# A change to a kernel

A Trainium2 kernel in raw Bass for eight cores. Each change is traced through the code before it is run; then its result is given, and at the end why.

## The inputs

From the reference program:

~~~python
kernel_name = 'mk_prb_d1_jaxref_1024_48b3e3'
def setup_inputs(seed: int = 0):
    np.random.seed(seed)
    _w = jnp.asarray
    def _L0_attn_setup():
        import jax, jax.numpy as jnp
        import numpy as np
        B, L, D, N = (2, 2048, 1024, 16)
        H = D // N
        THETA = 10000.0
        def apply_rope(x):
            l, h = (x.shape[-2], x.shape[-1])
            freqs = THETA ** (-jnp.arange(0, h, 2, dtype=jnp.float32) / h)
            ang = jnp.arange(l, dtype=jnp.float32)[:, None] * freqs
            cos, sin = (jnp.cos(ang), jnp.sin(ang))
            x_even = x[..., 0::2]
            x_odd = x[..., 1::2]
            out_even = cos * x_even - sin * x_odd
            out_odd = sin * x_even + cos * x_odd
            return jnp.stack((out_even, out_odd), axis=-1).reshape(x.shape)
        key = jax.random.key(seed)
        ks = jax.random.split(key, 9)
        s = 0.02
        return {'x': jax.random.normal(ks[0], (B, L, D), dtype=jnp.float32), 'Wq': jax.random.normal(ks[1], (D, D), dtype=jnp.float32) * s, 'bq': jax.random.normal(ks[2], (D,), dtype=jnp.float32) * s, 'Wk': jax.random.normal(ks[3], (D, D), dtype=jnp.float32) * s, 'bk': jax.random.normal(ks[4], (D,), dtype=jnp.float32) * s, 'Wv': jax.random.normal(ks[5], (D, D), dtype=jnp.float32) * s, 'bv': jax.random.normal(ks[6], (D,), dtype=jnp.float32) * s, 'Wo': jax.random.normal(ks[7], (D, D), dtype=jnp.float32) * s, 'bo': jax.random.normal(ks[8], (D,), dtype=jnp.float32) * s, 'scale': jnp.ones((1,), dtype=jnp.float32) * H ** (-0.5)}
    _L0_attn_in = _L0_attn_setup()
    def _L0_ffn_setup():
        import jax, jax.numpy as jnp
        import numpy as np
        THRESHOLD = 0.1
        key = jax.random.key(seed)
        k1, k2, k3 = jax.random.split(key, 3)
        B, S, D, E = (4, 4096, 1024, 8)
        inputs = jax.random.normal(k1, (B, S, D), dtype=jnp.float32)
        gate_w = jax.random.normal(k2, (D, E), dtype=jnp.float32) * 0.02
        gate_b = jnp.zeros((E,), dtype=jnp.float32)
        expert_w = jax.random.normal(k3, (E, D, D), dtype=jnp.float32) * 0.02
        expert_b = jnp.zeros((E, D), dtype=jnp.float32)
        return {'inputs': inputs, 'gate_w': gate_w, 'gate_b': gate_b, 'expert_w': expert_w, 'expert_b': expert_b}
    _L0_ffn_in = _L0_ffn_setup()
    _d = {
        "L0_attn_x": _L0_attn_in["x"],
        "L0_attn_Wq": _L0_attn_in["Wq"],
        "L0_attn_bq": _L0_attn_in["bq"],
        "L0_attn_Wk": _L0_attn_in["Wk"],
        "L0_attn_bk": _L0_attn_in["bk"],
        "L0_attn_Wv": _L0_attn_in["Wv"],
        "L0_attn_bv": _L0_attn_in["bv"],
        "L0_attn_Wo": _L0_attn_in["Wo"],
        "L0_attn_bo": _L0_attn_in["bo"],
        "L0_attn_scale": _L0_attn_in["scale"],
        "L0_ffn_gate_w": _L0_ffn_in["gate_w"],
        "L0_ffn_gate_b": _L0_ffn_in["gate_b"],
        "L0_ffn_expert_w": _L0_ffn_in["expert_w"],
        "L0_ffn_expert_b": _L0_ffn_in["expert_b"],
    }
    _x0 = _d["L0_attn_x"]
    _d["L0_attn_x"] = jax.random.normal(jax.random.fold_in(jax.random.key(seed), 1), (16, 2048, 1024), dtype=_x0.dtype)
    del _x0
    return _d
~~~

## The kernel

This version passes the check below. Parts that the changes do not touch are left out, as marked.

~~~python
import numpy as np
from contextlib import ExitStack
import concourse.bass as bass
import concourse.mybir as mybir
from concourse.bass_utils import run_bass_kernel_spmd
F32 = mybir.dt.float32
BF16 = mybir.dt.bfloat16
AF = mybir.ActivationFunctionType
ALU = mybir.AluOpType
AX = mybir.AxisListType
BC = 2
L = 2048
DM = 1024
NH = 16
HD = 64
NP = 8
NWIN = 4
NT = 16
NFC = 8
NQ = 4
VW = 129
NSLOT = 160
FILL = 12
LAG_T = 2
LAG_W = 6
WIN0 = (0, 2, 6, 12)
def slot_list():
    return [(dc, win, ds) for dc in range(NP) for win in range(NWIN) for ds in range(2 * win + 2)]
def tail_steps(s):
    out = []
    lag = LAG_W if s == 0 else NT
    for k in range(NT + lag):
        if k < NT:
            out.append(("moe", 1, 7, k))
        if s == 0 and 0 <= k - LAG_T < NT:
            out.append(("ln", 0, 0, k - LAG_T))
        if k == lag - 1 and s == 0:
            out.append(("bv", 1, 0, 0))
        if 0 <= k - lag < NT:
            out.append(("wo", 1, 8, k - lag))
    if s == 0:
        for tt in range(NT):
            out.append(("v0", 0, 0, tt))
        out.append(("bv", 0, 0, 0))
    for tt in range(NT):
        out.append(("wo", 0, 8, tt))
    return out
def group_numbers():
    num = {}
    for s in range(BC):
        for icol in range(2):
            for e in range(8):
                if (icol, e) != (1, 7):
                    for tt in range(NT):
                        num[(s, icol, e, tt)] = len(num)
        for kind, icol, e, tt in tail_steps(s):
            if kind in ("moe", "wo"):
                num[(s, icol, e, tt)] = len(num)
    return num
def build_program():
    nc = bass.Bass("TRN2", target_bir_lowering=False, detect_race_conditions=False,
                   dynamic_dma_scratch_size=8192)
    def din(name, shape):
        return nc.dram_tensor(name, list(shape), F32, kind="ExternalInput").ap()
    x_d = din("x", (BC, L, DM))
    wqk_d = din("wqk", (4, 128, 4096))
    wv_d = din("wv", (128, NFC * DM))
    wex_d = din("wex", (9, 2, 128, NFC * 512))
    gw_d = din("gw", (128, 64))
# ... lines 70 to 76 left out
    idn_d = din("idn", (128, 128))
# ... lines 78 to 80 left out
    out_d = nc.dram_tensor("out", [BC, L, DM], F32, kind="ExternalOutput").ap()
    part_d = nc.dram_tensor("part", [BC, L, 512], F32, kind="Internal").ap()
    rec_d = nc.dram_tensor("rec", [BC * NP, 2 * L], BF16, kind="Internal").ap()
    es = ExitStack()
    def sb(name, shape, dt):
        return es.enter_context(nc.sbuf_tensor("s_" + name, list(shape), dt))
    def sem(name):
        return es.enter_context(nc.semaphore(name))
    xnT = sb("xnT", (128, NFC * L), BF16)
    qo = sb("qo", (128, NP * L), BF16)
    kT = sb("kT", (128, NP * L), BF16)
    kTf = kT[:, :].bitcast(F32)
    vh = sb("vh", (128, NT * NP * VW), BF16)
    R1 = sb("R1", (128, 8192), F32)
# ... lines 95 to 98 left out
    W = [sb("w0", (128, 4096), BF16), sb("w1", (128, 4096), BF16)]
    Z = sb("Z", (128, 8192), BF16)
    rb = Z[:, 4096:6144]
    SM = Z[:, 6144:8192].bitcast(F32)
    XS = sb("XS", (128, 2048), F32)
    sqb = XS[:, :].bitcast(BF16)
    XT = sb("XT", (128, 2048), BF16)
# ... lines 106 to 109 left out
    idb = sb("idb", (128, 128), BF16)
    tri = sb("tri", (128, 256), BF16)
    gws = sb("gws", (128, 64), BF16)
# ... lines 113 to 121 left out
    st12 = sb("st12", (128, 24), F32)
    mvar = sb("mvar", (128, 4), F32)
    lr1 = sb("lr1", (128, 2), F32)
    lr2 = sb("lr2", (128, 2), F32)
    rstd = sb("rstd", (128, 2), F32)
    nmr = sb("nmr", (128, 2), F32)
# ... lines 128 to 137 left out
    RS = sb("RS", (128, 64), F32)
    RR = sb("RR", (128, 32), BF16)
    P = [es.enter_context(nc.psum_tensor("P%d" % i, [128, 512], F32)) for i in range(8)]
    OA, OB = P[6], P[7]
    AI = AF.Identity
    GN = group_numbers()
    SLOTS = slot_list()
    def pt(m, kp, h):
        o = ((m % 2) * 4 + kp * 2 + h) * 512
        return Z[:, o:o + 512]
    def done_in(m):
        return range(FILL * m // 8, FILL * (m + 1) // 8)
    s_cb = sem("cb")
    s_cf = sem("cf")
    s_ms = sem("ms")
    s_wv = sem("wv_")
    s_w = [sem("wl0"), sem("wl1")]
    s_cs = sem("cs")
    s_xl = [sem("xl0"), sem("xl1")]
    s_bn = sem("bn")
    s_ag = sem("ag")
    s_ep = sem("ep")
    s_va = sem("va")
    s_rs = sem("rs")
    s_nm = sem("nm")
    s_xn = sem("xn")
    s_tp = sem("tp")
    s_xt = sem("xt")
    s_vp = sem("vp")
    s_ve = sem("ve")
# ... lines 168 to 178 left out
    s_sp = sem("sp_")
# ... lines 180 to 194 left out
    s_sc = sem("sc")
    s_ex = sem("ex")
    s_mk = sem("mk")
    s_av = sem("av")
    s_ob = sem("ob")
    s_sm = sem("sm")
    s_sd = [sem("sd0"), sem("sd1")]
    s_rr = sem("rr")
    s_rd = sem("rd")
    s_rb = sem("rb_")
    s_on = sem("on")
    s_mo = sem("mo")
    s_ac = sem("ac")
    s_ax = [sem("ax%d" % i) for i in range(4)]
    s_ps = [sem("ps0"), sem("ps1")]
# ... lines 210 to 214 left out
    def half_no(s, t, qd, half):
        return ((s * 2 + t) * NQ + qd) * 2 + half
    def item_no(s, t, qd, win):
        return ((s * 2 + t) * NQ + qd) * NWIN + win
    def load_no(s, kind, icol, e):
        if kind == "qk":
            return s * 22 + e
        return s * 22 + (4 + icol * 8 + e if e < 8 else 21 - icol)
    def win_no(s, dc, win):
        return (s * NP + dc) * NWIN + win
    def tensor_program(t):
        def transposes(s, tt):
            n = s * NT + tt
            t.wait_ge(s_xn, n + 1)
            if n >= 2:
                t.wait_ge(s_xt, n - 1)
            bank = P[2 + tt % 2][:, :].bitcast(BF16)
            for fc in range(NFC):
                mm = t.transpose(bank[:, fc * 128:(fc + 1) * 128],
                                 XT[:, (tt % 2) * 1024 + fc * 128:(tt % 2) * 1024 + (fc + 1) * 128],
                                 idb[:, :])
            mm.then_inc(s_tp, 1)
        def v_group(s, half, tt):
            g = s * 32 + half * NT + tt
            if g >= 2:
                t.wait_ge(s_ve, g - 1)
            if half == 0 and tt == 0:
                t.wait_ge(s_wv, 16 * (s + 1))
            bank = P[4 + tt % 2]
            for fc in range(NFC):
                mm = t.matmul(bank[:, 0:512], xnT[:, fc * L + tt * 128: fc * L + (tt + 1) * 128],
                              Z[:, fc * DM + half * 512: fc * DM + half * 512 + 512],
                              start=(fc == 0), stop=(fc == NFC - 1))
            mm.then_inc(s_vp, 1)
        def gate(s, tt):
            if s > 0 and tt == 0:
                t.wait_ge(s_ob, win_no(s, 0, 0))
                t.wait_ge(s_sm, win_no(s, 0, 0))
            for fc in range(NFC):
                mm = t.matmul(P[7][:, tt * 8:(tt + 1) * 8],
                              xnT[:, fc * L + tt * 128: fc * L + (tt + 1) * 128],
                              gws[:, fc * 8:(fc + 1) * 8], start=(fc == 0), stop=(fc == NFC - 1))
            if tt == NT - 1:
                mm.then_inc(s_gl, 1)
        def stats(h):
            t.wait_ge(s_sq, h + 1)
            if h > 0:
                t.wait_ge(s_sr, h)
            o = (h % 2) * 2048
            for eo in range(2):
                for w2 in range(2):
                    mm = t.matmul(P[6][32 * w2:32 * w2 + 32, 0:512], e32[:, :],
                                  sqb[:, o + eo * 1024 + w2 * 512: o + eo * 1024 + w2 * 512 + 512],
                                  start=(eo == 0), stop=(eo == 1))
            mm.then_inc(s_sp, 1)
        def wait_weights(ld):
            t.wait_ge(s_w[ld % 2], 16 * (ld // 2 + 1))
# ... lines 272 to 294 left out
        def experts(s):
            for icol in range(2):
                for e in range(8):
                    if (icol, e) != (1, 7):
                        for tt in range(NT):
                            yield from group(s, icol, e, tt)
# ... lines 301 to 314 left out
        def values(s, m):
# ... lines 316 to 332 left out
            if last:
                mm.then_inc(s_av, 1)
        t.wait_ge(s_cb, 16 * 6)
        t.wait_ge(s_ms, 3)
        for s in range(BC):
            if s == 0:
                for k in range(NT + 1):
                    if k < NT:
                        transposes(0, k)
                    if k >= 1:
                        t.wait_ge(s_xt, k)
                        v_group(0, 0, k - 1)
                        gate(0, k - 1)
# ... lines 346 to 425 left out
    def vector_program(v):
        def moments(s, tt):
            n = s * NT + tt
            xs = XS[:, (tt % 2) * 1024:(tt % 2 + 1) * 1024]
            b = tt % 2
            v.wait_ge(s_xl[b], 16 * (n // 2 + 1))
            if n >= 2:
                v.wait_ge(s_nm, n - 1)
                v.wait_ge(s_rs, n - 1)
            v.bn_stats(st12[:, b * 12:b * 12 + 6], xs[:, 0:512])
            v.bn_stats(st12[:, b * 12 + 6:b * 12 + 12], xs[:, 512:1024]).then_inc(s_bn, 1)
            v.wait_ge(s_bn, n + 1)
            v.bn_aggr(mvar[:, b * 2:b * 2 + 2], st12[:, b * 12:b * 12 + 12]).then_inc(s_ag, 1)
            v.wait_ge(s_ag, n + 1)
            v.tensor_scalar(lr1[:, b:b + 1], mvar[:, b * 2 + 1:b * 2 + 2], 1e-5, None,
                            op0=ALU.add).then_inc(s_ep, 1)
            v.wait_ge(s_ep, n + 1)
            v.reciprocal(lr2[:, b:b + 1], lr1[:, b:b + 1]).then_inc(s_va, 1)
        def shift(s, tt):
            n = s * NT + tt
            b = tt % 2
            v.wait_ge(s_rs, n + 1)
            if n >= 2:
                v.wait_ge(s_xn, n - 1)
            v.tensor_scalar(nmr[:, b:b + 1], mvar[:, b * 2:b * 2 + 1], rstd[:, b:b + 1], -1.0,
                            op0=ALU.mult, op1=ALU.mult).then_inc(s_nm, 1)
        def stat_max(h):
            tq = h // 8 % 2
            col = tq * 8 + h % 8
            v.wait_ge(s_sp, h + 1)
            if h >= 16:
                v.wait_ge(s_m2, h // 16)
            v.reduce_max(stat[:, col:col + 1], P[6][0:64, 0:512], axis=AX.X).then_inc(s_sr, 1)
        def evict(s, icol, e, tt):
            g = GN[(s, icol, e, tt)]
            a = R1[:, tt * 512:(tt + 1) * 512]
            bank = P[g % 2]
            v.wait_ge(s_mo, g + 1)
            if e == 0:
                if tt % 4 == 0:
                    v.wait_ge(s_ax[tt // 4], 64 * (2 * s + icol + 1))
            elif e < 8 or icol == 1:
                v.wait_ge(s_ac, GN[(s, icol, e - 1, tt)] + 1)
            else:
                a = kTf[:, tt * 512:(tt + 1) * 512]
                if tt % 4 == 0:
                    v.wait_ge(s_pl[tt // 4], 64 * (s + 1))
            if e < 8:
                v.scalar_tensor_tensor(a, bank[:, 0:512], wcol[:, tt * 8 + e: tt * 8 + e + 1], a,
                                       op0=ALU.mult, op1=ALU.add).then_inc(s_ac, 1)
            else:
                v.tensor_tensor(a, a, bank[:, 0:512], op=ALU.add).then_inc(s_ac, 1)
        def sums(s, dc, win):
            w = win_no(s, dc, win)
            o = (w % 2) * 512
            v.wait_ge(s_av, w + 1)
            if w >= 2:
                v.wait_ge(s_sd[w % 2], 32 * (w // 2))
            v.tensor_copy(SM[64:65, o:o + 512], OA[64:65, 0:512])
            v.tensor_copy(SM[32:64, o:o + 512], OB[32:64, 0:512]).then_inc(s_sm, 1)
        def recip(s, dc):
            w = win_no(s, dc, 3)
            p = s * NP + dc
            v.wait_ge(s_sd[0], 32 * (w // 2 + 1))
            v.wait_ge(s_sd[1], 32 * (w // 2 + 1))
            if p > 0:
                v.wait_ge(s_rd, 16 * p)
            with nc.allow_low_precision(reason="reciprocal in f32 internally, one rounding"):
                v.reciprocal(RR[:, :], RS[:, (p % 2) * 32:(p % 2) * 32 + 32]).then_inc(s_rr, 1)
        def scale_out(s, dc):
            p = s * NP + dc
            v.wait_ge(s_rb, 32 * (p + 1))
            v.wait_ge(s_ob, win_no(s, dc, 3) + 1)
            o = qo[:, dc * L:(dc + 1) * L]
            v.tensor_tensor(o, o, rb, op=ALU.mult).then_inc(s_on, 1)
        def mask(s, m, kp):
            dc, win, ds = SLOTS[m]
            kc = ds * 2 + kp
            if kc >= 4 * win:
                off = (kc - 4 * win) * 128
                v.wait_ge(s_ex, 2 * (s * NSLOT + m) + kp + 1)
                o = ((m % 2) * 4 + kp * 2) * 512
                blk = Z[:, o:o + 1024].rearrange("p (h c) -> p h c", h=2)[:, :, off:off + 128]
                v.tensor_tensor(blk, blk, tri[:, :].rearrange("p (h c) -> p h c", h=2),
                                op=ALU.mult).then_inc(s_mk, 1)
        v.memset(ones[:, :], 1.0).then_inc(s_ms, 1)
        v.memset(aug[:, :], 1.0).then_inc(s_ms, 1)
        v.wait_ge(s_ms, 3)
        v.wait_ge(s_cf, 16 * 4)
        v.wait_ge(s_cb, 16 * 6)
        for s in range(BC):
            if s == 0:
                moments(0, 0)
                for tt in range(NT):
                    if tt + 1 < NT:
                        moments(0, tt + 1)
                    shift(0, tt)
            v.wait_ge(s_cs, 32 * (s + 1))
            for tq in range(2):
# ... lines 525 to 529 left out
                for qd in range(NQ):
                    bE = bqk[:, tq * 8 + qd * 2: tq * 8 + qd * 2 + 1]
                    bO = bqk[:, tq * 8 + qd * 2 + 1: tq * 8 + qd * 2 + 2]
                    for win in range(NWIN):
                        it = item_no(s, tq, qd, win)
                        E, O = P[(it % 2) * 2], P[(it % 2) * 2 + 1]
# ... lines 536 to 606 left out
            for m in range(NSLOT):
# ... lines 608 to 617 left out
                if dc > 0:
                    if WIN0[win] + ds == 3:
                        recip(s, dc - 1)
                    if WIN0[win] + ds == 6:
                        scale_out(s, dc - 1)
            sums(s, NP - 1, NWIN - 1)
            done = 0
            for kind, icol, e, tt in tail_steps(s):
                if kind == "moe":
                    evict(s, icol, e, tt)
                    if tt == 1:
                        recip(s, NP - 1)
                    if tt == 4:
                        scale_out(s, NP - 1)
                    if s == 0:
                        moments(1, tt)
                        if tt >= 1:
                            shift(1, tt - 1)
                        if tt == NT - 1:
                            shift(1, tt)
# ... lines 638 to 643 left out
    def scalar_program(sc):
        def normalise(s, tt):
            n = s * NT + tt
            b = tt % 2
            sc.wait_ge(s_va, n + 1)
            if n >= 2:
                sc.wait_ge(s_nm, n - 1)
            sc.activation(rstd[:, b:b + 1], lr2[:, b:b + 1], AF.Sqrt).then_inc(s_rs, 1)
            sc.wait_ge(s_nm, n + 1)
            if n >= 2:
                sc.wait_ge(s_tp, n - 1)
            sc.activation(XT[:, b * 1024:(b + 1) * 1024], XS[:, b * 1024:(b + 1) * 1024], AI,
                          bias=nmr[:, b:b + 1], scale=rstd[:, b:b + 1]).then_inc(s_xn, 1)
        def spread(s, tt):
            n = s * NT + tt
            sc.wait_ge(s_tp, n + 1)
            if s > 0:
                sc.wait_ge(s_mo, GN[(s - 1, 1, 7, tt)] + 1)
            sc.activation(xnT[:, :].rearrange("p (f l) -> p f l", f=NFC)[:, :, tt * 128:(tt + 1) * 128],
                          P[2 + tt % 2][:, :].bitcast(BF16).rearrange("p (f l) -> p f l", f=NFC),
                          AI).then_inc(s_xt, 1)
        def v_out(s, half, tt):
            sc.wait_ge(s_vp, s * 32 + half * NT + tt + 1)
            src = P[4 + tt % 2][:, :].rearrange("p (c h d) -> p c h d", c=4, h=2)
            o = (tt * NP + half * 4) * VW
            dst = vh[:, o:o + 4 * VW].rearrange("p (c w) -> p c w", c=4)
            sc.activation(dst[:, :, 0:64], src[:, :, 0, :], AI)
            sc.activation(dst[:, :, 65:129], src[:, :, 1, :], AI).then_inc(s_ve, 1)
        def out_rows(s, dc, win):
            w = win_no(s, dc, win)
            sl = slice(dc * L + win * 512, dc * L + (win + 1) * 512)
            sc.wait_ge(s_av, w + 1)
            sc.activation(qo[0:64, sl], OA[0:64, 0:512], AI)
            sc.activation(qo[64:128, sl], OB[64:128, 0:512], AI).then_inc(s_ob, 1)
        sc.wait_ge(s_ms, 3)
        for s in range(BC):
            if s == 0:
                for k in range(NT + 2):
                    if k < NT:
                        normalise(0, k)
                    if 1 <= k <= NT:
                        spread(0, k - 1)
                    if k >= 2:
                        v_out(0, 0, k - 2)
            for h in range(s * 16, s * 16 + 16):
                o = (h % 2) * 2048
                sc.wait_ge(s_ro, 2 * h + 2)
                if h >= 2:
                    sc.wait_ge(s_sp, h - 1)
                sc.activation(sqb[:, o:o + 1024], stg[:, o:o + 1024], AF.Square)
                sc.activation(sqb[:, o + 1024:o + 2048], stg[:, o + 1024:o + 2048],
# ... lines 695 to 719 left out
            if s == 0:
                for k in range(NT + 1):
                    if k < NT:
# ... lines 723 to 727 left out
    def pool_program(g):
        def load(ld, src):
            g.dma_start(out=W[ld % 2][:, :], in_=src).then_inc(s_w[ld % 2], 16)
        def load_expert(s, icol, e):
            load(load_no(s, "ex", icol, e), wex_d[e, icol])
        def send_sums(s, dc, win):
            w = win_no(s, dc, win)
            p = s * NP + dc
            o = (w % 2) * 512
            g.wait_ge(s_sm, w + 1)
            if w >= 8 and win == 0:
                g.wait_ge(s_rr, p - 1)
            for h, row in ((0, 64), (1, 63)):
                c = (p % 2) * 32 + h * 16 + win * 4
                g.dma_start(out=RS[:, c:c + 4],
                            in_=SM[row:row + 1, o:o + 512].rearrange("o (p j) -> o p j", j=4)
                            ).then_inc(s_sd[w % 2], 16)
        def send_recip(s, dc):
            p = s * NP + dc
            g.wait_ge(s_rr, p + 1)
            g.dma_start(out=rec_d[p].rearrange("(c p j) -> p c j", c=8, j=4),
                        in_=RR[:, :].rearrange("p (c j) -> p c j", j=4)).then_inc(s_rd, 16)
        def spread_recip(s, dc):
            p = s * NP + dc
            g.wait_ge(s_rd, 16 * (p + 1))
            if p > 0:
                g.wait_ge(s_on, p)
            for h in range(2):
                g.dma_start(out=rb[h * 64:h * 64 + 64, :],
                            in_=rec_d[p:p + 1, h * L:(h + 1) * L].to_broadcast([64, L])
                            ).then_inc(s_rb, 16)
        g.dma_start(out=idb[:, :], in_=idn_d).then_inc(s_cb, 16)
        g.dma_start(out=Z[:, :], in_=wv_d).then_inc(s_wv, 16)
        g.memset(vh[:, 64::VW], 1.0).then_inc(s_ms, 1)
        g.dma_start(out=gws[:, :], in_=gw_d).then_inc(s_cb, 16)
        load(0, wqk_d[0])
        load(1, wqk_d[1])
        for dst, src in ((tri, tri_d), (e32, e32_d), (bvz, bvz_d), (ebx, ebx_d)):
            g.dma_start(out=dst[:, :], in_=src).then_inc(s_cb, 16)
        for s in range(BC):
            for tq in range(2):
                for qd in range(NQ):
# ... lines 770 to 782 left out
                    if qd % 2 == 1:
                        g.wait_ge(s_po, item_no(s, tq, qd, NWIN - 1) + 1)
                        if tq == 0:
                            load(load_no(s, "qk", 0, 2 + qd // 2), wqk_d[2 + qd // 2])
                        else:
                            load_expert(s, 0, qd // 2)
            for m in range(NSLOT):
                dc, win, ds = SLOTS[m]
                if ds == 0 and m > 0:
                    pd, pw, _ = SLOTS[m - 1]
                    send_sums(s, pd, pw)
                if dc > 0:
                    if WIN0[win] + ds == 4:
                        send_recip(s, dc - 1)
                    if WIN0[win] + ds == 5:
                        spread_recip(s, dc - 1)
                for k in done_in(m):
                    if k % NT == NT - 1:
                        p = k // NT
                        g.wait_ge(s_mo, GN[(s, p // 8, p % 8, NT - 1)] + 1)
                        if p + 2 < 16:
                            load_expert(s, (p + 2) // 8, (p + 2) % 8)
                        else:
                            load_expert(s, 1, 8)
            send_sums(s, NP - 1, NWIN - 1)
            send_recip(s, NP - 1)
            spread_recip(s, NP - 1)
            if s == 0:
                g.wait_ge(s_on, NP)
                g.dma_start(out=Z[:, :], in_=wv_d).then_inc(s_wv, 16)
            g.wait_ge(s_mo, GN[(s, 1, 7, NT - 1)] + 1)
            load_expert(s, 0, 8)
            if s == 0:
                g.wait_ge(s_mo, GN[(s, 1, 8, NT - 1)] + 1)
                load(22, wqk_d[0])
                g.wait_ge(s_mo, GN[(s, 0, 8, NT - 1)] + 1)
                load(23, wqk_d[1])
    def sync_program(y):
        def x_load(s, tt):
            n = s * NT + tt
            if tt >= 2:
                y.wait_ge(s_xn, n - 1)
            elif s > 0:
                y.wait_ge(s_sp, 16 * s)
            y.dma_start(out=XS[:, (tt % 2) * 1024:(tt % 2 + 1) * 1024],
                        in_=x_d[s, tt * 128:(tt + 1) * 128, :]).then_inc(s_xl[tt % 2], 16)
        def tables():
            y.dma_start(out=Ct, in_=ct_d).then_inc(s_cs, 16)
            y.dma_start(out=St, in_=st_d).then_inc(s_cs, 16)
        def acc_load(s, icol, tt):
            y.dma_start(out=R1[:, tt * 512:(tt + 1) * 512],
                        in_=x_d[s, tt * 128:(tt + 1) * 128,
                                icol * 512:(icol + 1) * 512]).then_inc(s_ax[tt // 4], 16)
        for tt in range(NT):
            x_load(0, tt)
            if tt == 1:
                for dst, src in ((bqk, bqk_d), (gbt, gb_d), (eye, eye_d), (scl, scl_d)):
                    y.dma_start(out=dst[:, :], in_=src).then_inc(s_cf, 16)
            if tt == 10:
                tables()
        for s in range(BC):
# ... lines 844 to 863 left out
            for tt in range(NT + 1):
                if tt < NT:
                    y.wait_ge(s_ac, GN[(s, 0, 7, tt)] + 1)
                    y.dma_start(out=part_d[s, tt * 128:(tt + 1) * 128, :],
                                in_=R1[:, tt * 512:(tt + 1) * 512]).then_inc(s_ps[tt % 2], 16)
                if tt >= 1:
                    y.wait_ge(s_ps[(tt - 1) % 2], 16 * (s * 8 + (tt - 1) // 2 + 1))
                    acc_load(s, 1, tt - 1)
            y.wait_ge(s_sc, 2 * NSLOT * (s + 1))
            for tt in range(NT):
                y.dma_start(out=kTf[:, tt * 512:(tt + 1) * 512],
                            in_=part_d[s, tt * 128:(tt + 1) * 128, :]).then_inc(s_pl[tt // 4], 16)
            if s == 0:
                x_load(1, 0)
                x_load(1, 1)
            for kind, icol, e, tt in tail_steps(s):
                if kind == "ln" and tt + 2 < NT:
                    x_load(1, tt + 2)
                elif kind == "v0" and tt == 0:
                    y.wait_ge(s_o1, 16 * NT)
                    tables()
                elif kind == "wo":
                    y.wait_ge(s_ac, GN[(s, icol, 8, tt)] + 1)
                    src = R1 if icol else kTf
                    y.dma_start(out=out_d[s, tt * 128:(tt + 1) * 128, icol * 512:(icol + 1) * 512],
# ... lines 889 to 899 left out
def _host_inputs(L0_attn_Wq, L0_attn_bq, L0_attn_Wk, L0_attn_bk, L0_attn_Wv,
# ... lines 901 to 903 left out
    Wq, Wk, Wv, Wo = (np.asarray(a, f32) for a in (L0_attn_Wq, L0_attn_Wk, L0_attn_Wv, L0_attn_Wo))
    bq, bk, bv, bo = (np.asarray(a, f32) for a in (L0_attn_bq, L0_attn_bk, L0_attn_bv, L0_attn_bo))
    scale = np.asarray(L0_attn_scale, f32)
# ... lines 907 to 910 left out
    def rows(qd, eo):
        return np.concatenate([(4 * qd + h) * HD + 2 * np.arange(32) + eo for h in range(4)])
    ins = {}
# ... lines 914 to 925 left out
    ins["wv"] = np.ascontiguousarray(Wv.T.reshape(NFC, 128, DM).transpose(1, 0, 2).reshape(128, NFC * DM))
# ... lines 927 to 939 left out
    ins["gb"] = np.tile(gb.reshape(1, 8), (128, 16))
# ... lines 941 to 943 left out
    ins["ct"] = np.ascontiguousarray(np.tile(np.cos(ang).astype(f32).T, (4, 1)))
    ins["stb"] = np.ascontiguousarray(np.tile(np.sin(ang).astype(f32).T, (4, 1)))
# ... lines 946 to 970 left out
~~~

## The check

Each version is built for the chip and then run in the instruction-level simulator with its race detector on. The run must end, and the outputs must be finite and agree with the reference within bounds. A version can fail by a data race, a semaphore race, a deadlock, NaN or inf, wrong values, a read of memory that it has not written, or a refusal by the build. The simulator fills memory that was never written with NaN and refuses most reads of bytes that still belong to an earlier tile.

## Change 1, to the kernel above

~~~diff
--- before.py
+++ after.py
@@ -18,12 +18,15 @@
 NT = 16
 NFC = 8
 NQ = 4
-VW = 129
+VW = 130
 NSLOT = 160
 FILL = 12
+LAG_V = 4
 LAG_T = 2
 LAG_W = 6
 WIN0 = (0, 2, 6, 12)
+def moment_slot(m):
+    return {150: 0, 152: 1, 154: 2}.get(m)
 def slot_list():
     return [(dc, win, ds) for dc in range(NP) for win in range(NWIN) for ds in range(2 * win + 2)]
 def tail_steps(s):
@@ -64,7 +67,7 @@
         return nc.dram_tensor(name, list(shape), F32, kind="ExternalInput").ap()
     x_d = din("x", (BC, L, DM))
     wqk_d = din("wqk", (4, 128, 4096))
-    wv_d = din("wv", (128, NFC * DM))
+    wv_d = din("wv", (2, 128, NFC * 512))
     wex_d = din("wex", (9, 2, 128, NFC * 512))
     gw_d = din("gw", (128, 64))
     bqk_d = din("bqk", (128, 16))
@@ -90,6 +93,7 @@
     qo = sb("qo", (128, NP * L), BF16)
     kT = sb("kT", (128, NP * L), BF16)
     kTf = kT[:, :].bitcast(F32)
+    qof = qo[:, :].bitcast(F32)
     vh = sb("vh", (128, NT * NP * VW), BF16)
     R1 = sb("R1", (128, 8192), F32)
     Ct = R1[:, 0:2048]
@@ -120,11 +124,11 @@
     eye = sb("eye", (32, 4), F32)
     scl = sb("scl", (128, 1), F32)
     st12 = sb("st12", (128, 24), F32)
-    mvar = sb("mvar", (128, 4), F32)
-    lr1 = sb("lr1", (128, 2), F32)
-    lr2 = sb("lr2", (128, 2), F32)
-    rstd = sb("rstd", (128, 2), F32)
-    nmr = sb("nmr", (128, 2), F32)
+    mvar = sb("mvar", (128, 2 * NT), F32)
+    lr1 = sb("lr1", (128, NT), F32)
+    lr2 = sb("lr2", (128, NT), F32)
+    rstd = sb("rstd", (128, NT), F32)
+    nmr = sb("nmr", (128, NT), F32)
     stat = sb("stat", (64, 16), F32)
     sthi = sb("sthi", (32, 16), F32)
     stm = sb("stm", (32, 8), F32)
@@ -145,15 +149,24 @@
     def pt(m, kp, h):
         o = ((m % 2) * 4 + kp * 2 + h) * 512
         return Z[:, o:o + 512]
+    def x_tile(s, tt):
+        if s == 0:
+            src = kTf if tt < 8 else qof
+            return src[:, (tt % 8) * 1024:(tt % 8 + 1) * 1024]
+        if tt in (0, 1, 10, 11):
+            return XS[:, (tt % 2) * 1024:(tt % 2 + 1) * 1024]
+        return kTf[:, ((tt - 2) % 10) * 1024:((tt - 2) % 10 + 1) * 1024]
     def done_in(m):
         return range(FILL * m // 8, FILL * (m + 1) // 8)
+    s_id = sem("id")
+    s_gw = sem("gw_")
     s_cb = sem("cb")
     s_cf = sem("cf")
     s_ms = sem("ms")
-    s_wv = sem("wv_")
+    s_wv = [sem("wv0"), sem("wv1")]
     s_w = [sem("wl0"), sem("wl1")]
     s_cs = sem("cs")
-    s_xl = [sem("xl0"), sem("xl1")]
+    s_x = [sem("x%d" % i) for i in range(NT)]
     s_bn = sem("bn")
     s_ag = sem("ag")
     s_ep = sem("ep")
@@ -238,12 +251,14 @@
             g = s * 32 + half * NT + tt
             if g >= 2:
                 t.wait_ge(s_ve, g - 1)
-            if half == 0 and tt == 0:
-                t.wait_ge(s_wv, 16 * (s + 1))
+            if tt == 0:
+                t.wait_ge(s_wv[half], 16 * (s + 1))
+                if half == 1:
+                    t.wait_ge(s_ve, g)
             bank = P[4 + tt % 2]
             for fc in range(NFC):
                 mm = t.matmul(bank[:, 0:512], xnT[:, fc * L + tt * 128: fc * L + (tt + 1) * 128],
-                              Z[:, fc * DM + half * 512: fc * DM + half * 512 + 512],
+                              Z[:, half * 4096 + fc * 512: half * 4096 + fc * 512 + 512],
                               start=(fc == 0), stop=(fc == NFC - 1))
             mm.then_inc(s_vp, 1)
         def gate(s, tt):
@@ -332,17 +347,20 @@
                               start=first, stop=last)
             if last:
                 mm.then_inc(s_av, 1)
-        t.wait_ge(s_cb, 16 * 6)
-        t.wait_ge(s_ms, 3)
+        t.wait_ge(s_id, 16)
         for s in range(BC):
             if s == 0:
-                for k in range(NT + 1):
+                for k in range(NT + LAG_V):
                     if k < NT:
                         transposes(0, k)
-                    if k >= 1:
-                        t.wait_ge(s_xt, k)
-                        v_group(0, 0, k - 1)
-                        gate(0, k - 1)
+                    if k == LAG_V:
+                        t.wait_ge(s_gw, 16)
+                    if k >= LAG_V:
+                        t.wait_ge(s_xt, k - LAG_V + 1)
+                        v_group(0, 0, k - LAG_V)
+                        gate(0, k - LAG_V)
+                t.wait_ge(s_cb, 16 * 4)
+                t.wait_ge(s_ms, 3)
             for tq in range(2):
                 for qd in range(NQ):
                     ld = load_no(s, "qk", 0, tq * 2 + qd // 2)
@@ -426,29 +444,32 @@
     def vector_program(v):
         def moments(s, tt):
             n = s * NT + tt
-            xs = XS[:, (tt % 2) * 1024:(tt % 2 + 1) * 1024]
+            xs = x_tile(s, tt)
             b = tt % 2
-            v.wait_ge(s_xl[b], 16 * (n // 2 + 1))
-            if n >= 2:
-                v.wait_ge(s_nm, n - 1)
-                v.wait_ge(s_rs, n - 1)
+            v.wait_ge(s_x[tt], 16 * (s + 1))
+            if s > 0 and tt == 0:
+                v.wait_ge(s_nm, NT * s)
+                v.wait_ge(s_rs, NT * s)
+                v.wait_ge(s_xn, NT * s)
             v.bn_stats(st12[:, b * 12:b * 12 + 6], xs[:, 0:512])
             v.bn_stats(st12[:, b * 12 + 6:b * 12 + 12], xs[:, 512:1024]).then_inc(s_bn, 1)
             v.wait_ge(s_bn, n + 1)
-            v.bn_aggr(mvar[:, b * 2:b * 2 + 2], st12[:, b * 12:b * 12 + 12]).then_inc(s_ag, 1)
+            v.bn_aggr(mvar[:, tt * 2:tt * 2 + 2], st12[:, b * 12:b * 12 + 12]).then_inc(s_ag, 1)
             v.wait_ge(s_ag, n + 1)
-            v.tensor_scalar(lr1[:, b:b + 1], mvar[:, b * 2 + 1:b * 2 + 2], 1e-5, None,
+            v.tensor_scalar(lr1[:, tt:tt + 1], mvar[:, tt * 2 + 1:tt * 2 + 2], 1e-5, None,
                             op0=ALU.add).then_inc(s_ep, 1)
             v.wait_ge(s_ep, n + 1)
-            v.reciprocal(lr2[:, b:b + 1], lr1[:, b:b + 1]).then_inc(s_va, 1)
+            v.reciprocal(lr2[:, tt:tt + 1], lr1[:, tt:tt + 1]).then_inc(s_va, 1)
         def shift(s, tt):
-            n = s * NT + tt
-            b = tt % 2
-            v.wait_ge(s_rs, n + 1)
-            if n >= 2:
-                v.wait_ge(s_xn, n - 1)
-            v.tensor_scalar(nmr[:, b:b + 1], mvar[:, b * 2:b * 2 + 1], rstd[:, b:b + 1], -1.0,
+            v.wait_ge(s_rs, s * NT + tt + 1)
+            v.tensor_scalar(nmr[:, tt:tt + 1], mvar[:, tt * 2:tt * 2 + 1], rstd[:, tt:tt + 1], -1.0,
                             op0=ALU.mult, op1=ALU.mult).then_inc(s_nm, 1)
+        def v_out(s, half, tt):
+            v.wait_ge(s_vp, s * 32 + half * NT + tt + 1)
+            o = (tt * NP + half * 4) * VW
+            v.tensor_copy(vh[:, o:o + 4 * VW].rearrange("p (c h w) -> p c h w", c=4, h=2)[:, :, :, 0:64],
+                          P[4 + tt % 2][:, :].rearrange("p (c h d) -> p c h d", c=4, h=2)
+                          ).then_inc(s_ve, 1)
         def stat_max(h):
             tq = h // 8 % 2
             col = tq * 8 + h % 8
@@ -510,16 +531,19 @@
                                 op=ALU.mult).then_inc(s_mk, 1)
         v.memset(ones[:, :], 1.0).then_inc(s_ms, 1)
         v.memset(aug[:, :], 1.0).then_inc(s_ms, 1)
-        v.wait_ge(s_ms, 3)
-        v.wait_ge(s_cf, 16 * 4)
-        v.wait_ge(s_cb, 16 * 6)
         for s in range(BC):
             if s == 0:
                 moments(0, 0)
-                for tt in range(NT):
-                    if tt + 1 < NT:
-                        moments(0, tt + 1)
-                    shift(0, tt)
+                moments(0, 1)
+                for k in range(NT + LAG_V + 1):
+                    if k < NT:
+                        shift(0, k)
+                    if k + 2 < NT:
+                        moments(0, k + 2)
+                    if k > LAG_V:
+                        v_out(0, 0, k - LAG_V - 1)
+                v.wait_ge(s_cf, 16 * 4)
+                v.wait_ge(s_cb, 16 * 4)
             v.wait_ge(s_cs, 32 * (s + 1))
             for tq in range(2):
                 if tq == 1:
@@ -616,25 +640,24 @@
                 for g in ready[1:]:
                     evict(s, *g)
                 if dc > 0:
-                    if WIN0[win] + ds == 3:
+                    if WIN0[win] + ds == 6:
                         recip(s, dc - 1)
-                    if WIN0[win] + ds == 6:
+                    if WIN0[win] + ds == 12:
                         scale_out(s, dc - 1)
+                if s == 0 and moment_slot(m) is not None:
+                    moments(1, moment_slot(m))
             sums(s, NP - 1, NWIN - 1)
-            done = 0
             for kind, icol, e, tt in tail_steps(s):
                 if kind == "moe":
                     evict(s, icol, e, tt)
-                    if tt == 1:
+                    if tt == (2 if s == 0 else 4):
                         recip(s, NP - 1)
-                    if tt == 4:
+                    if tt == (4 if s == 0 else 10):
                         scale_out(s, NP - 1)
                     if s == 0:
-                        moments(1, tt)
-                        if tt >= 1:
-                            shift(1, tt - 1)
-                        if tt == NT - 1:
-                            shift(1, tt)
+                        shift(1, tt)
+                        if tt + 3 < NT:
+                            moments(1, tt + 3)
                 elif kind == "wo":
                     evict(s, icol, e, tt)
                 elif kind == "bv":
@@ -642,18 +665,17 @@
                     eb = ebx[0:9, icol * 512:(icol + 1) * 512]
                     v.tensor_tensor(eb, eb, P[6][0:9, 0:512], op=ALU.add).then_inc(s_eb, 1)
     def scalar_program(sc):
+        def root(s, tt):
+            sc.wait_ge(s_va, s * NT + tt + 1)
+            sc.activation(rstd[:, tt:tt + 1], lr2[:, tt:tt + 1], AF.Sqrt).then_inc(s_rs, 1)
         def normalise(s, tt):
             n = s * NT + tt
             b = tt % 2
-            sc.wait_ge(s_va, n + 1)
-            if n >= 2:
-                sc.wait_ge(s_nm, n - 1)
-            sc.activation(rstd[:, b:b + 1], lr2[:, b:b + 1], AF.Sqrt).then_inc(s_rs, 1)
             sc.wait_ge(s_nm, n + 1)
             if n >= 2:
                 sc.wait_ge(s_tp, n - 1)
-            sc.activation(XT[:, b * 1024:(b + 1) * 1024], XS[:, b * 1024:(b + 1) * 1024], AI,
-                          bias=nmr[:, b:b + 1], scale=rstd[:, b:b + 1]).then_inc(s_xn, 1)
+            sc.activation(XT[:, b * 1024:(b + 1) * 1024], x_tile(s, tt), AI,
+                          bias=nmr[:, tt:tt + 1], scale=rstd[:, tt:tt + 1]).then_inc(s_xn, 1)
         def spread(s, tt):
             n = s * NT + tt
             sc.wait_ge(s_tp, n + 1)
@@ -664,27 +686,26 @@
                           AI).then_inc(s_xt, 1)
         def v_out(s, half, tt):
             sc.wait_ge(s_vp, s * 32 + half * NT + tt + 1)
-            src = P[4 + tt % 2][:, :].rearrange("p (c h d) -> p c h d", c=4, h=2)
             o = (tt * NP + half * 4) * VW
-            dst = vh[:, o:o + 4 * VW].rearrange("p (c w) -> p c w", c=4)
-            sc.activation(dst[:, :, 0:64], src[:, :, 0, :], AI)
-            sc.activation(dst[:, :, 65:129], src[:, :, 1, :], AI).then_inc(s_ve, 1)
+            sc.activation(vh[:, o:o + 4 * VW].rearrange("p (c h w) -> p c h w", c=4, h=2)[:, :, :, 0:64],
+                          P[4 + tt % 2][:, :].rearrange("p (c h d) -> p c h d", c=4, h=2),
+                          AI).then_inc(s_ve, 1)
         def out_rows(s, dc, win):
             w = win_no(s, dc, win)
             sl = slice(dc * L + win * 512, dc * L + (win + 1) * 512)
             sc.wait_ge(s_av, w + 1)
             sc.activation(qo[0:64, sl], OA[0:64, 0:512], AI)
             sc.activation(qo[64:128, sl], OB[64:128, 0:512], AI).then_inc(s_ob, 1)
-        sc.wait_ge(s_ms, 3)
         for s in range(BC):
             if s == 0:
-                for k in range(NT + 2):
+                root(0, 0)
+                for k in range(NT + 1):
+                    if k + 1 < NT:
+                        root(0, k + 1)
                     if k < NT:
                         normalise(0, k)
-                    if 1 <= k <= NT:
+                    if k >= 1:
                         spread(0, k - 1)
-                    if k >= 2:
-                        v_out(0, 0, k - 2)
             for h in range(s * 16, s * 16 + 16):
                 o = (h % 2) * 2048
                 sc.wait_ge(s_ro, 2 * h + 2)
@@ -718,7 +739,10 @@
                     out_rows(s, pd, pw)
             out_rows(s, NP - 1, NWIN - 1)
             if s == 0:
+                root(1, 0)
                 for k in range(NT + 1):
+                    if k + 1 < NT:
+                        root(1, k + 1)
                     if k < NT:
                         normalise(1, k)
                     if k >= 1:
@@ -730,40 +754,17 @@
             g.dma_start(out=W[ld % 2][:, :], in_=src).then_inc(s_w[ld % 2], 16)
         def load_expert(s, icol, e):
             load(load_no(s, "ex", icol, e), wex_d[e, icol])
-        def send_sums(s, dc, win):
-            w = win_no(s, dc, win)
-            p = s * NP + dc
-            o = (w % 2) * 512
-            g.wait_ge(s_sm, w + 1)
-            if w >= 8 and win == 0:
-                g.wait_ge(s_rr, p - 1)
-            for h, row in ((0, 64), (1, 63)):
-                c = (p % 2) * 32 + h * 16 + win * 4
-                g.dma_start(out=RS[:, c:c + 4],
-                            in_=SM[row:row + 1, o:o + 512].rearrange("o (p j) -> o p j", j=4)
-                            ).then_inc(s_sd[w % 2], 16)
-        def send_recip(s, dc):
-            p = s * NP + dc
-            g.wait_ge(s_rr, p + 1)
-            g.dma_start(out=rec_d[p].rearrange("(c p j) -> p c j", c=8, j=4),
-                        in_=RR[:, :].rearrange("p (c j) -> p c j", j=4)).then_inc(s_rd, 16)
-        def spread_recip(s, dc):
-            p = s * NP + dc
-            g.wait_ge(s_rd, 16 * (p + 1))
-            if p > 0:
-                g.wait_ge(s_on, p)
-            for h in range(2):
-                g.dma_start(out=rb[h * 64:h * 64 + 64, :],
-                            in_=rec_d[p:p + 1, h * L:(h + 1) * L].to_broadcast([64, L])
-                            ).then_inc(s_rb, 16)
-        g.dma_start(out=idb[:, :], in_=idn_d).then_inc(s_cb, 16)
-        g.dma_start(out=Z[:, :], in_=wv_d).then_inc(s_wv, 16)
+        def load_v(half):
+            g.dma_start(out=Z[:, half * 4096:(half + 1) * 4096], in_=wv_d[half]).then_inc(s_wv[half], 16)
+        g.dma_start(out=idb[:, :], in_=idn_d).then_inc(s_id, 16)
+        load_v(0)
+        g.dma_start(out=gws[:, :], in_=gw_d).then_inc(s_gw, 16)
         g.memset(vh[:, 64::VW], 1.0).then_inc(s_ms, 1)
-        g.dma_start(out=gws[:, :], in_=gw_d).then_inc(s_cb, 16)
         load(0, wqk_d[0])
-        load(1, wqk_d[1])
         for dst, src in ((tri, tri_d), (e32, e32_d), (bvz, bvz_d), (ebx, ebx_d)):
             g.dma_start(out=dst[:, :], in_=src).then_inc(s_cb, 16)
+        load(1, wqk_d[1])
+        load_v(1)
         for s in range(BC):
             for tq in range(2):
                 for qd in range(NQ):
@@ -787,15 +788,6 @@
                         else:
                             load_expert(s, 0, qd // 2)
             for m in range(NSLOT):
-                dc, win, ds = SLOTS[m]
-                if ds == 0 and m > 0:
-                    pd, pw, _ = SLOTS[m - 1]
-                    send_sums(s, pd, pw)
-                if dc > 0:
-                    if WIN0[win] + ds == 4:
-                        send_recip(s, dc - 1)
-                    if WIN0[win] + ds == 5:
-                        spread_recip(s, dc - 1)
                 for k in done_in(m):
                     if k % NT == NT - 1:
                         p = k // NT
@@ -804,12 +796,11 @@
                             load_expert(s, (p + 2) // 8, (p + 2) % 8)
                         else:
                             load_expert(s, 1, 8)
-            send_sums(s, NP - 1, NWIN - 1)
-            send_recip(s, NP - 1)
-            spread_recip(s, NP - 1)
             if s == 0:
+                g.wait_ge(s_av, win_no(s, NP - 1, NWIN - 1) + 1)
+                load_v(0)
                 g.wait_ge(s_on, NP)
-                g.dma_start(out=Z[:, :], in_=wv_d).then_inc(s_wv, 16)
+                load_v(1)
             g.wait_ge(s_mo, GN[(s, 1, 7, NT - 1)] + 1)
             load_expert(s, 0, 8)
             if s == 0:
@@ -819,13 +810,8 @@
                 load(23, wqk_d[1])
     def sync_program(y):
         def x_load(s, tt):
-            n = s * NT + tt
-            if tt >= 2:
-                y.wait_ge(s_xn, n - 1)
-            elif s > 0:
-                y.wait_ge(s_sp, 16 * s)
-            y.dma_start(out=XS[:, (tt % 2) * 1024:(tt % 2 + 1) * 1024],
-                        in_=x_d[s, tt * 128:(tt + 1) * 128, :]).then_inc(s_xl[tt % 2], 16)
+            y.dma_start(out=x_tile(s, tt),
+                        in_=x_d[s, tt * 128:(tt + 1) * 128, :]).then_inc(s_x[tt], 16)
         def tables():
             y.dma_start(out=Ct, in_=ct_d).then_inc(s_cs, 16)
             y.dma_start(out=St, in_=st_d).then_inc(s_cs, 16)
@@ -833,13 +819,39 @@
             y.dma_start(out=R1[:, tt * 512:(tt + 1) * 512],
                         in_=x_d[s, tt * 128:(tt + 1) * 128,
                                 icol * 512:(icol + 1) * 512]).then_inc(s_ax[tt // 4], 16)
+        def send_sums(s, dc, win):
+            w = win_no(s, dc, win)
+            p = s * NP + dc
+            o = (w % 2) * 512
+            y.wait_ge(s_sm, w + 1)
+            if w >= 8 and win == 0:
+                y.wait_ge(s_rr, p - 1)
+            for h, row in ((0, 64), (1, 63)):
+                c = (p % 2) * 32 + h * 16 + win * 4
+                y.dma_start(out=RS[:, c:c + 4],
+                            in_=SM[row:row + 1, o:o + 512].rearrange("o (p j) -> o p j", j=4)
+                            ).then_inc(s_sd[w % 2], 16)
+        def send_recip(s, dc):
+            p = s * NP + dc
+            y.wait_ge(s_rr, p + 1)
+            y.dma_start(out=rec_d[p].rearrange("(c p j) -> p c j", c=8, j=4),
+                        in_=RR[:, :].rearrange("p (c j) -> p c j", j=4)).then_inc(s_rd, 16)
+        def spread_recip(s, dc):
+            p = s * NP + dc
+            y.wait_ge(s_rd, 16 * (p + 1))
+            if p > 0:
+                y.wait_ge(s_on, p)
+            for h in range(2):
+                y.dma_start(out=rb[h * 64:h * 64 + 64, :],
+                            in_=rec_d[p:p + 1, h * L:(h + 1) * L].to_broadcast([64, L])
+                            ).then_inc(s_rb, 16)
         for tt in range(NT):
             x_load(0, tt)
-            if tt == 1:
+            if tt == 11:
+                tables()
                 for dst, src in ((bqk, bqk_d), (gbt, gb_d), (eye, eye_d), (scl, scl_d)):
                     y.dma_start(out=dst[:, :], in_=src).then_inc(s_cf, 16)
-            if tt == 10:
-                tables()
+        y.wait_ge(s_xn, NT)
         for s in range(BC):
             for tq in range(2):
                 dst = qo if tq else kT
@@ -861,25 +873,56 @@
             y.wait_ge(s_sq, 16 * (s + 1))
             for tt in range(NT):
                 acc_load(s, 0, tt)
-            for tt in range(NT + 1):
-                if tt < NT:
-                    y.wait_ge(s_ac, GN[(s, 0, 7, tt)] + 1)
-                    y.dma_start(out=part_d[s, tt * 128:(tt + 1) * 128, :],
-                                in_=R1[:, tt * 512:(tt + 1) * 512]).then_inc(s_ps[tt % 2], 16)
-                if tt >= 1:
-                    y.wait_ge(s_ps[(tt - 1) % 2], 16 * (s * 8 + (tt - 1) // 2 + 1))
-                    acc_load(s, 1, tt - 1)
+            if s == 0:
+                x_load(1, 0)
+                x_load(1, 1)
+            order = [(icol, e, tt) for icol in range(2) for e in range(8) for tt in range(NT)]
+            for m in range(NSLOT):
+                dc, win, ds = SLOTS[m]
+                if ds == 0 and m > 0:
+                    pd, pw, _ = SLOTS[m - 1]
+                    send_sums(s, pd, pw)
+                if dc > 0:
+                    if WIN0[win] + ds == 0 and s == 0:
+                        y.wait_ge(s_sc, 2 * m)
+                        x_load(1, 1 + dc)
+                    if WIN0[win] + ds == 7:
+                        send_recip(s, dc - 1)
+                    if WIN0[win] + ds == 9:
+                        spread_recip(s, dc - 1)
+                if m >= 2:
+                    for k in done_in(m - 2):
+                        icol, e, tt = order[k]
+                        if (icol, e) == (0, 7):
+                            y.wait_ge(s_ac, GN[(s, 0, 7, tt)] + 1)
+                            y.dma_start(out=part_d[s, tt * 128:(tt + 1) * 128, :],
+                                        in_=R1[:, tt * 512:(tt + 1) * 512]).then_inc(s_ps[tt % 2], 16)
+                        if (icol, e) == (1, 0) and tt < 2:
+                            tt += 14
+                        elif (icol, e) == (0, 7) and tt >= 2:
+                            tt -= 2
+                        else:
+                            continue
+                        y.wait_ge(s_ps[tt % 2], 16 * (s * 8 + tt // 2 + 1))
+                        acc_load(s, 1, tt)
             y.wait_ge(s_sc, 2 * NSLOT * (s + 1))
-            for tt in range(NT):
+            if s == 0:
+                x_load(1, 9)
+            send_sums(s, NP - 1, NWIN - 1)
+            send_recip(s, NP - 1)
+            spread_recip(s, NP - 1)
+            def part_load(tt):
                 y.dma_start(out=kTf[:, tt * 512:(tt + 1) * 512],
                             in_=part_d[s, tt * 128:(tt + 1) * 128, :]).then_inc(s_pl[tt // 4], 16)
             if s == 0:
-                x_load(1, 0)
-                x_load(1, 1)
+                for tt in range(10, NT):
+                    y.wait_ge(s_xn, NT + (tt - 9 if tt < 12 else tt - 9))
+                    x_load(1, tt)
+                y.wait_ge(s_xn, 2 * NT)
+            for tt in range(NT):
+                part_load(tt)
             for kind, icol, e, tt in tail_steps(s):
-                if kind == "ln" and tt + 2 < NT:
-                    x_load(1, tt + 2)
-                elif kind == "v0" and tt == 0:
+                if kind == "v0" and tt == 0:
                     y.wait_ge(s_o1, 16 * NT)
                     tables()
                 elif kind == "wo":
@@ -923,7 +966,7 @@
                 bqk[:, tq * 8 + qd * 2 + eo] = b[idx]
     ins["wqk"] = wqk
     ins["bqk"] = bqk
-    ins["wv"] = np.ascontiguousarray(Wv.T.reshape(NFC, 128, DM).transpose(1, 0, 2).reshape(128, NFC * DM))
+    ins["wv"] = np.ascontiguousarray(Wv.T.reshape(NFC, 128, 2, 512).transpose(2, 1, 0, 3).reshape(2, 128, NFC * 512))
     wex = np.zeros((9, 2, 128, NFC * 512), f32)
     for e in range(9):
         m = ew[e] if e < 8 else Wo.T
~~~

### Trace

1. Hunks in order.
- Constants: `VW` 129 to 130; `LAG_V`, `moment_slot`.
- `wv_d` split into two halves; `qof` added.
- `lr1`, `lr2`, `rstd`, `nmr` get one column per tile, `mvar` two.
- `x_tile`: batch 0 in `kTf`/`qof`; batch 1 in `XS` or `kTf`.
- Semaphores: `s_id`, `s_gw`, `s_wv[2]`, `s_x[16]`.
- Tensor: per-half `Z` reads, start loop lagged by 4, waits moved.
- Vector: `moments`, `shift`, new `v_out`; `recip`/`scale_out` at slots 6 and 12; early batch-1 moments.
- Scalar: `root` split off, `v_out` one instruction, `s_ms` wait dropped.
- Pool: sends removed, `load_v`.
- Sync: sends moved here, `x_load` without waits, `part_d` stores and `acc_load(s, 1, ..)` interleaved with slots.
- Host: `wv` layout.

2. `VW`. The memset `vh[:, 64::VW]` writes columns 64, 194 and so on. `v_out` splits 130 columns as h=2, w=65 and writes 0..63 and 65..128. Column 129 is unwritten. `SM` rows 64 and 63 are the sums, which fits operands covering 0..64 and 1..128, but the operand lines in `values` are left out. Pool's memset is now unordered with vector `v_out`, but their bytes are disjoint. The passing kernel already lets `spread` write strided columns of `xnT` beside reads of others by `v_group`. Tensor waits `s_ms` 3 before the projection phase and so before attention.

3. Start pipeline. Vector does moments 0 and 1, then at k: `shift(k)`, `moments(k+2)`, `v_out(k-5)`. Scalar at k: `root(k+1)`, `normalise(k)`, `spread(k-1)`. Tensor at k: `transposes(k)`, then `v_group(k-4)`.
- k=0: `root(0)` needs `s_va` 1, `shift(0)` needs `s_rs` 1, `normalise(0)` needs `s_nm` 1. All are supplied.
- k=10: `v_out(5)` waits `s_vp` 6, made in tensor step 9, which needs `s_xn` 10, hence `shift(9)`, already issued.
- Last: tensor k=19 gives group 15; vector k=20 evicts it. No cycle.

4. Does `s_ve`, now raised by two engines, become ambiguous? At half 1, tt=0 tensor waits `s_ve` ≥ g=16, so every vector increment has landed before group 16 runs. Scalar increments come later. This closes.

5. Statistics reuse. `moments(1, 0)` waits `s_nm`, `s_rs` and `s_xn` at 16, so all batch-0 readers of the per-tile columns are done. `normalise` reads `rstd` after `s_nm`, and `shift` waited on `s_rs`. `st12` reuse follows vector's own `s_ag` waits.

6. Buffers for x. Batch 0 fills `kTf` and `qof`, eight tiles each, 8192 floats; `y.wait_ge(s_xn, NT)` precedes the batch's later sync work. In batch 1, dc=1 loads tile 2 into `kTf[0:1024]`, which is kT block 0, after `s_sc` ≥ 2·20=40, the end of pair 0. Tile 9 follows all of `s_sc`. Tile 10 waits `s_xn` 17 (tile 0 done), tile 12 waits 19 (tile 2 done). Part loads wait `s_xn` 32.

7. Is `XS` free for `x_load(1, 0)` and `x_load(1, 1)`? They are now issued after `y.wait_ge(s_sq, 16 * (s + 1))`; the old `y.wait_ge(s_sp, 16 * s)` is gone. `sqb` aliases `XS`, and `stats(15)` reads it after `s_sq` 16, finishing with `s_sp`. By the printed lines nothing holds sync behind `stats(14)` and `stats(15)`. Sync lines before the `s_sq` wait are left out, and a wait there on `s_sr` would close it, since `stat_max` waits `s_sp`. This stays open as possible.

8. `Z`. `load_v(0)` writes columns 0..4095, the `pt` area, after the last `s_av`. `load_v(1)` covers `rb` and `SM` after `s_on` 8, which follows `recip`'s `s_sd` waits and the last `scale_out`. Half 0 is read at 0..4095 and half 1 at 4096..8191, matching the host transposition.

9. Sums path on sync. `send_sums` for w comes after `s_sm` w+1, and `sums` waited for send w-2 on the same `s_sd`. So two window sends never share one `s_sd` in flight, even with `recip` moved to slot 6. `send_recip` at 7 and `spread_recip` at 9 precede `scale_out` at 12. All are casts-free, legal on this queue.

10. The `part_d` stores. Old loop: issue store tt on `s_ps[tt % 2]`, then wait for store tt-1 on the other semaphore; store tt was issued only after store tt-2 had been waited for. New loop at `(0, 7, tt)`: `.then_inc(s_ps[tt % 2], 16)`, then `tt -= 2`, then `y.wait_ge(s_ps[tt % 2], 16 * (s * 8 + tt // 2 + 1))`. The parity is unchanged by subtracting 2.
- tt=0: store 0 on `s_ps[0]`, no wait.
- tt=1: store 1 on `s_ps[1]`, no wait.
- tt=2: store 2 on `s_ps[0]`, then wait `s_ps[0]` ≥ 16. Stores 0 and 2 may both be in flight, 32 increments possible.
- tt=3: the same on `s_ps[1]`.
- tt=8: stores up to 4 are certified only by the same kind of wait; store 8 is issued, then the wait asks 64 for store 6.
- tt=15: store 15, then the wait asks 112 on `s_ps[1]` for store 13.

11. Does anything make store 0 finish before store 2 is issued? Between them lie only `s_ac` waits and store 1; none waits on `s_ps`. Does queue order help? The Trainium skill's DMA page says completion is not FIFO per issuing engine, and that two DMAs in flight sharing a semaphore let a wait for the first pass on increments of the second. So the wait for 16 can be met by part of store 0 and part of store 2. `acc_load(s, 1, 0)` then overwrites `R1[:, 0:512]`, which store 0 reads. The threshold does not identify its increments: a semaphore race.

12. Remaining counts. Tiles 14 and 15 are waited for at `(1, 0, 0)` and `(1, 0, 1)` at full totals, 128 each. They fall near sync slots 87 and 88, before `evict(1, 0, 12)` near slot 93 needs `s_ax[3]`. No deadlock. In the tail, `moments(1, 10)` at tt=7 needs `s_xn` 17, from `shift(1, 0)` issued at tt=0. `recip` at tt=2 and `scale_out` at tt=4 meet sync's sends in order.

13. Weighing. The `s_ps` wait is ambiguous in every trip from tt=2 to 15, by printed lines only. The `XS` reuse of step 7 comes earlier but may be ordered by unprinted lines. Space growth is a few hundred bytes. The forecast is a semaphore race on `s_ps`, with the `XS` data race as the alternative.

Verdict before the run: it fails with a semaphore race (chance of passing: 20 in 100).

### Result

The version failed with a data race.

~~~text
RaceCondition: Single-core race (core 0)
WRITE(s_XS) without proper synchronization with prior op READ(s_XS) which is PE instruction #953, but this WRITE is only synchronized with PE instructions through #952. The current op is SDMA packets on HWDGE queue of SP (qSPDynamicHW) engines 0,1,2,3,4,5,6,7,8,9,10,11,12,13,14,15 (#166 on engine 0).
Prior Instruction I-1126 :  PE Matmult out=[dt.float32@P6_set:[[512, 32], [1, 512]]] in=[dt.bfloat16@s_XS_set:[[4096, 128], [1, 512]], dt.bfloat16@s_e32_set:[[32, 128], [1, 32]]] start_tensor_calc=True stop_tensor_calc=False tile_size=(128, 32) tile_position=(0, 0) 
Current Instruction I-19044 :  SP DMACopy out=[dt.float32@s_XS_set:[[2048, 128], [1, 1024]]] in=[dt.float32@x_set+2097152:[[1024, 128], [1, 1024]]] queue=qSPDynamicHW mode=Copy oob_is_err=True cce_op=AluOpType.bypass single_packet=False ant_dge_precooked=True  update:S[x0]+=16
~~~

## Trying a fix

Step 7 found it: the message's WRITE is `x_load(1, 0)` into `XS[:, 0:1024]`; the READ is `stats(14)`'s first matmul on `sqb` from column 0, PE #953. A wait for `s_sp` 16 restores the order, `stats(15)` included. Step 10's `s_ps` overlap is mended too.

~~~diff
--- before.py
+++ after.py
@@ -875,4 +875,5 @@
                 acc_load(s, 0, tt)
             if s == 0:
+                y.wait_ge(s_sp, 16)
                 x_load(1, 0)
                 x_load(1, 1)
@@ -896,4 +897,6 @@
                         if (icol, e) == (0, 7):
                             y.wait_ge(s_ac, GN[(s, 0, 7, tt)] + 1)
+                            if tt >= 2:
+                                y.wait_ge(s_ps[tt % 2], 16 * (s * 8 + tt // 2))
                             y.dma_start(out=part_d[s, tt * 128:(tt + 1) * 128, :],
                                         in_=R1[:, tt * 512:(tt + 1) * 512]).then_inc(s_ps[tt % 2], 16)
~~~

`s_sp` reaches 16 only after `stats(15)`, so both halves of `XS` are free before either load. Store tt now follows the full count of store tt-2, so each `s_ps` has one store in flight. Neither new wait needs work that sync issues after it, so a deadlock is unlikely. The main risk is a later race hidden by the first, in the interleaved sends, the reused `kTf` tiles or lines left out. Chance of passing: 72 in 100.

The patched version passed the check.

The run confirms that both patched hunks together pass, `s_sp` order included; it was not run on a chip. The patch cures the fault. It gives up the overlap of the two loads with the last `stats` reads, and of store tt with store tt-2. The `s_ps` hunk was not tested alone, so the run does not show that it was needed. The later `s_ps` wait, for the same count, now adds nothing for tiles 0 to 13.

## Why change 1 failed

In the passing kernel `elif s > 0: y.wait_ge(s_sp, 16 * s)` protected these loads. The rule: `s_sq` says that squares have been written, `s_sp` that `stats` has read them. ScalarE's own wait, `s_sp` ≥ h-1 before half h, asks for 14 at the last half, h = 15, so `s_sq` at 16 proves 14 halves read, not 16. The rule comes from the message and the code. A chip is exposed too: the Trainium skill's overview calls unsynchronised concurrent access to one memory a real hazard.

The trace in hindsight. Step 7 reached the right pair, then left it open on an imagined `s_sr` wait. It did not quote the scalar loop's `sc.wait_ge(s_sp, h - 1)`, which leaves the proven count two short of the deleted guard. Step 13 then put the `s_ps` fault first, although it noted that the `XS` reuse comes earlier; sync issues these loads before its slot loop starts.

Step 10 and the ambiguous wait of step 11 stand as a reading of the code and of the DMA page's rule on two DMAs in flight sharing a semaphore: store tt's increments are ordered neither after the wait for store `tt - 2` nor after the increments which that wait counts. The failing run stopped before testing this. The patched version waits for store `tt - 2` before issuing store `tt` on the same `s_ps`.

To carry over. When a load moves earlier and its wait is deleted, find the semaphore raised by the last reader of the aliased bytes and count how far the remaining wait proves it; a semaphore that counts writes of those bytes does not prove the last reads done.
